# A change to a kernel

A Trainium2 kernel in raw Bass. Each change is traced through the code before it is run; then its result is given, and at the end why.

## The inputs

From the reference program:

~~~python
kernel_name = 'mk_cond_seq_d2_seqx_r2_d5aec8'
~~~

The reference program's inputs, by name, type and shape:

~~~text
x: float32 [2, 2048, 512]
cond_1024: float32 [2, 512]
mask_BxSxSx11_ik0: int32 [2, 2048, 2048, 11]
L0_cond_W_self: float32 [512, 1024]
L0_cond_b_self: float32 [512]
L0_cond_w_bias: float32 [11]
L0_cond_b_bias: float32 []
L0_cond_Wq: float32 [2, 512, 512]
L0_cond_bq: float32 [2, 512]
L0_cond_Wk: float32 [2, 512, 512]
L0_cond_bk: float32 [2, 512]
L0_cond_Wout: float32 [2, 16, 32, 512]
L0_cond_bout: float32 [2, 512]
L1_cond_Wqkv: float32 [512, 1536]
L1_cond_bqkv: float32 [1536]
L1_cond_Wproj: float32 [512, 512]
L1_cond_bproj: float32 [512]
L1_cond_W1: float32 [512, 2048]
L1_cond_b1: float32 [2048]
L1_cond_W2: float32 [2048, 512]
L1_cond_b2: float32 [512]
L1_cond_Wt: float32 [512, 3072]
L1_cond_bt: float32 [3072]
L1_cond_g1: float32 [512]
L1_cond_be1: float32 [512]
L1_cond_g2: float32 [512]
L1_cond_be2: float32 [512]
~~~

## The kernel

This version passes the check below. Parts that the changes do not touch are left out, as marked.

~~~python
import concourse.bass as bass
from concourse import mybir
from contextlib import ExitStack
import numpy as np
F32 = mybir.dt.float32
F32R = mybir.dt.float32r
I32 = mybir.dt.int32
ALU = mybir.AluOpType
ACT = mybir.ActivationFunctionType
AX = mybir.AxisListType
P = 128
B = 2
S = 2048
D = 512
DC = D // P
H = 16
HD = D // H
NONGT = 20
L = 11
HM = H * NONGT
HPC = P // HD
GM = HPC * NONGT
# ... lines 23 to 50 left out
def steps(eng, sem, first=0):
    count = [0]
    def link(ins):
        count[0] += 1
        ins.then_inc(sem, 1)
        eng.wait_ge(sem, first + count[0])
    return link
def raw(ap):
    return ap.bitcast(F32)
class Mem:
    def __init__(self, nc, ctx, tag):
        self.nc, self.ctx, self.tag, self.used = nc, ctx, tag, []
    def sb(self, name, shape, dt=F32):
        return self.ctx.enter_context(self.nc.sbuf_tensor(f"{self.tag}_{name}", shape, dt))
    def ps(self, name, shape=(P, 512), dt=F32):
        return self.ctx.enter_context(self.nc.psum_tensor(f"{self.tag}_{name}", list(shape), dt))
    def sem(self, name):
        self.used.append(self.nc.alloc_semaphore(f"{self.tag}_{name}"))
        return self.used[-1]
# ... lines 70 to 75 left out
    def sems(self, name, n):
        return [self.sem(f"{name}{i}") for i in range(n)]
def setup_phase(nc, io, keep):
    with ExitStack() as ctx:
        m = Mem(nc, ctx, "set")
        NB = S // 512
        cols, ident = keep["cols"], keep["ident"]
        WsT = m.sb("WsT", [P, 2 * DC, D])
        Wsn = m.sb("Wsn", [P, DC, D])
        WkT_Gs = m.sb("WkT_Gs", [P, 2 * DC * B * HM])
        WkT = WkT_Gs[:, 0:2 * DC * D].rearrange("p (d c n) -> p d c n", d=2, c=DC)
# ... lines 87 to 121 stand in the diff
        block = m.block()
        LW, VB, r4 = keep["LW"], keep["VB"], keep["r4"]
        def col(name, i=0, n=1):
            at = COLS[name][0] + i
            return cols[:, at:at + n]
# ... lines 127 to 132 stand in the diff
            sp.dma_start(ident[:], io["ident"]).then_inc(ld_small, 16)
            sp.dma_start(keep["floor4"][:], io["floor4"]).then_inc(ld_small, 16)
# ... lines 135 to 162 stand in the diff
                        at = 32 * (2 * k + b)
                        sp.dma_start(raw(r4[2 * k + h:2 * k + h + 1, b, :]), raw(row_parts[at:at + 1, h, :])).then_inc(st, 16)
            sp.wait_ge(cleared, 3)
            for b in range(B):
                for d in range(2):
                    sp.wait_ge(vp_ready, 2 * b + d + 1)
                    for r in range(HPC):
                        dst = VB[r * NONGT:(r + 1) * NONGT, b, d, :, r * HD:(r + 1) * HD]
# ... lines 171 to 190 stand in the diff
        def _(pool):
# ... lines 192 to 197 stand in the diff
            for b in range(B):
                pool.wait_ge(w1_ready, B)
                nc.gpsimd.tensor_tensor(LW[:, 1, b, :, 0:D], WsT[:, 0:DC, :], LW[:, 0, b, :, 0:D], ALU.subtract).then_inc(w1_ready, 1)
# ... lines 201 to 222 stand in the diff
                                                      qnz[:, j].rearrange("p b m -> p (b m)"), ALU.add, ALU.add)
            last.then_inc(sf_ready, 1)
            dve.wait_ge(kt_done, 1)
            for d in range(2):
                for j in range(DC):
# ... lines 228 to 234 stand in the diff
                last = nc.vector.tensor_copy(dst, src)
            last.then_inc(K_ready, 1)
            for n in range(16):
                d, fc, half = n // 8, n // 2 % 4, n % 2
                dve.wait_ge(G_done, n + 1)
# ... lines 240 to 257 stand in the diff
                scale = tp[:, 8 * k + DC:8 * k + 2 * DC, :].rearrange("p c b -> p b c")
                link(nc.vector.tensor_scalar_add(scale1[:, k], scale, 1.0))
                link(nc.vector.tensor_tensor(moda[:, k], scale1[:, k], g, ALU.mult))
                link(nc.vector.tensor_tensor(modb[:, k], scale1[:, k], be, ALU.mult))
# ... lines 262 to 303 stand in the diff
                    last = mm(pb[0][:, j * B:(j + 1) * B], WsT[:, DC + c, j * P:(j + 1) * P], cond_v[:, c, :], c == 0, c == DC - 1)
            last.then_inc(cq_done, 1)
            for j in range(DC):
# ... lines 307 to 337 stand in the diff
                for j in range(DC):
                    for c in range(DC):
                        last = mm(pb[3][:, (d * DC + j) * 40:(d * DC + j + 1) * 40], WkT[:, d, c, j * P:(j + 1) * P],
                                  sf20[:, c, :], c == 0, c == DC - 1)
            last.then_inc(kt_done, 1)
            pe.wait_ge(ld_q, 32)
            pe.wait_ge(K_ready, 1)
            for n in range(16):
                d, fc, half = n // 8, n // 2 % 4, n % 2
                if n >= 2:
                    pe.wait_ge(G_ready, n - 1)
                for k in range(2):
                    j = 2 * half + k
# ... lines 351 to 387 stand in the diff
                    for ic in range(DC):
# ... lines 389 to 395 stand in the diff
    with ExitStack() as ctx:
        m = Mem(nc, ctx, "gat")
        NT = B * S // P
        NB = S // P
        LW, VB, r4, ident = keep["LW"], keep["VB"], keep["r4"], keep["ident"]
        MW = 2 * NONGT * L
        xT = [m.sb(f"xT{i}", [P, DC, P]) for i in range(2)]
        xs = [m.sb(f"xs{i}", [P, 2, DC, P], F32R) for i in range(2)]
        xrow = [m.sb(f"xrow{i}", [P, D]) for i in range(2)]
# ... lines 405 to 410 left out
        count = m.sb("count", [P, 2 * NONGT])
        vb = m.sb("vb", [P, 2 * NONGT])
        neg = m.sb("neg", [P, 2 * NONGT])
        open_ = m.sb("open", [P, 2 * NONGT])
        bias = m.sb("bias", [P, 2 * NONGT])
        aff = m.sb("aff", [P, 2, HM])
        prob = m.sb("prob", [P, 2, HM])
        top = m.sb("top", [P, 2 * H])
        total = m.sb("total", [P, 2 * H])
        wT = m.sb("wT", [GM, 2, DC * P])
# ... lines 421 to 425 left out
        ones_ready = m.sem("ones_ready")
        loaded = m.sems("loaded", 2)
        row_loaded = m.sems("row_loaded", 2)
        stored = m.sems("stored", 2)
        x_split, x_part, mask_ready, mask_part = [m.sem(x) for x in ("x_split", "x_part", "mask_ready", "mask_part")]
        n_done, n_ready, aff_done, aff_read, sub_ready, exp_ready = [
            m.sem(x) for x in ("n_done", "n_ready", "aff_done", "aff_read", "sub_ready", "exp_ready")]
        sf_done, w_ready, wT_done, wT_ready, att_done, x1_ready, mask_read, dv = [
            m.sem(x) for x in ("sf_done", "w_ready", "wT_done", "wT_ready", "att_done", "x1_ready", "mask_read", "dv")]
        block = m.block()
        xT_v = io["xT"].rearrange("b (c p) n -> p c b n", p=P)
        def per_batch(eng, body):
            for b in range(B):
                tiles(eng, NB, 2, lambda t, s: body(t + b * NB, s, b, t))
        @block.sync
        def _(sp):
            def load(t, s, b, tb):
                sp.dma_start(xT[s][:], xT_v[:, :, b, bass.ds(tb * P, P)]).then_inc(loaded[s], 16)
                sp.dma_start(msk[s][:], io["mask"][bass.ds(t * P, P), :]).then_inc(loaded[s], 16)
            def load_row(t, s):
                sp.dma_start(xrow[s][:], io["x"][bass.ds(t * P, P), :]).then_inc(row_loaded[s], 16)
            def store(t, s):
                sp.wait_ge(x1_ready, t + 1)
                sp.dma_start(io["x1_d"][bass.ds(t * P, P), :], x1[s][:]).then_inc(stored[s], 16)
# ... lines 450 to 468 left out
        def _(pool):
# ... lines 470 to 472 left out
            def body(t, s, b, tb):
# ... lines 474 to 478 left out
                nc.gpsimd.tensor_tensor(xs[s][:, 0], xT[s][:], zeros[:].to_broadcast([P, DC, P]), ALU.add).then_inc(x_part, 1)
                nc.gpsimd.tensor_copy(mf[s][:], msk[s][:]).then_inc(mask_part, 1)
                pool.wait_ge(x_part, t + 1)
                nc.gpsimd.tensor_tensor(xs[s][:, 1], xT[s][:], xs[s][:, 0], ALU.subtract).then_inc(x_split, 1)
                pool.wait_ge(mask_part, t + 1)
                nc.gpsimd.tensor_tensor(mw[s][:], mf[s][:], keep["wl_bc"][:], ALU.mult).then_inc(mask_ready, 1)
            per_batch(pool, body)
        @block.scalar
        def _(act):
            def body(t, s, b, tb):
# ... lines 489 to 493 left out
                nc.scalar.activation(wT[:], p_wT[0:GM], ACT.Identity).then_inc(wT_ready, 1)
            per_batch(act, body)
        @block.vector
        def _(dve):
            NL = 6
            def mask_terms(t, s, first):
                link = steps(dve, dv, first)
                dve.wait_ge(mask_ready, t + 1)
                nc.vector.tensor_reduce(count[:], mf[s][:].rearrange("p (k l) -> p k l", l=L), AX.X, ALU.add)
                nc.vector.tensor_reduce(vb[:], mw[s][:].rearrange("p (k l) -> p k l", l=L), AX.X, ALU.add).then_inc(mask_read, 1)
# ... lines 504 to 507 left out
            def row_flags(t, s):
                dve.wait_ge(n_done, t + 1)
                nc.vector.tensor_scalar(n4[s][:], p_n[0:4, 0:P], 0.0, keep["floor4"][:], ALU.not_equal, ALU.max).then_inc(n_ready, 1)
            def rest(t, s):
# ... lines 512 to 515 left out
                nc.vector.scalar_tensor_tensor(x1[s][:], p_sf[s][:], 0.0, xrow[s][:], ALU.max, ALU.add).then_inc(x1_ready, 1)
            mask_terms(0, 0, 0)
            row_flags(0, 0)
            def body(t, s, b, tb):
                link = steps(dve, dv, t * NL + 2)
# ... lines 521 to 528 left out
                nc.vector.tensor_tensor(a4, p_aff[:, :, 0:HM].rearrange("p d (h m) -> p d h m", m=NONGT),
                                        heads(open_[:]), ALU.mult).then_inc(aff_read, 1)
# ... lines 531 to 533 left out
                nc.vector.tensor_tensor(a4, a4, of_head(top[:]), ALU.subtract).then_inc(sub_ready, 1)
                if before(t, NT - 1):
                    mask_terms(t + 1, 1 - s, t * NL + 4)
                link = steps(dve, dv, t * NL + (6 if before(t, NT - 1) else 4))
# ... lines 538 to 541 left out
                nc.vector.tensor_tensor(p4, p4, of_head(total[:]), ALU.mult).then_inc(w_ready, 1)
# ... lines 543 to 608 left out
        last = nc.vector.bn_stats(stats[:, nt, :], x[:, nt, :])
# ... lines 610 to 612 left out
        last = nc.vector.bn_aggr(mv[:, nt, :], stats[:, nt, :])
# ... lines 614 to 623 left out
NORM_LINKS = 8
def qkv_phase(nc, io, keep):
    with ExitStack() as ctx:
        m = Mem(nc, ctx, "qkv")
        NCH = B * S // 512
        cols, ident, modA, modB = keep["cols"], keep["ident"], keep["modA"], keep["modB"]
# ... lines 630 to 647 left out
        var_ready, root_ready, xn_ready, tr_done, h_hi, h_lo = [
# ... lines 649 to 724 left out
        def _(dve):
            def norm(i, s):
                link = steps(dve, dv, i * NORM_LINKS)
# ... lines 728 to 795 left out
def attention_phase(nc, io, keep):
    with ExitStack() as ctx:
        m = Mem(nc, ctx, "att")
        NG = B * H // 2
        MT = S // P
        ST = 2 * MT
        KD = 3 * HD
# ... lines 803 to 805 left out
        U = 2
# ... lines 807 to 815 left out
        ident = keep["ident"]
# ... lines 817 to 819 left out
        ones = m.sb("ones", [P, HD])
# ... lines 821 to 831 left out
        loaded, v_loaded, o_stored = m.sems("loaded", U), m.sems("v_loaded", 2), m.sem("o_stored")
        cleared, s_done, exp_done, m_done, m_read = [m.sem(x) for x in ("cleared", "s_done", "exp_done", "m_done", "m_read")]
        top_ready, nm_hi, step_done, added, o_copied = [
            m.sem(x) for x in ("top_ready", "nm_hi", "step_done", "added", "o_copied")]
        z_packed, inverted, z_kept = [m.sem(x) for x in ("z_packed", "inverted", "z_kept")]
        top_rows = m.sems("top_rows", U)
        first_sent, sent = m.sems("first_sent", 2), m.sems("sent", 2)
        head_loaded = m.sems("head_loaded", 2)
        weights_early, first_o, first_z = m.sem("weights_early"), m.sem("first_o"), m.sem("first_z")
# ... lines 841 to 887 left out
        def load_part(eng, g, i):
            k, at = g % U, slice(g % 2 * S, (g % 2 + 1) * S)
            if i < 3:
                dst, src = qs[k][i * HD:(i + 1) * HD], q_v[(0, 0, 1)[i], g // 2, :, :, at]
            else:
                dst, src = ks[k][(i - 3) * HD:(i - 2) * HD], k_v[(0, 1, 0)[i - 3], g // 2, :, :, at]
            eng.dma_start(raw(dst), src).then_inc(loaded[k], 16)
        def load_head(eng, h):
            for i in range(6):
                if i < 3:
                    dst, src = qs[0][i * HD:(i + 1) * HD, h], q_v[(0, 0, 1)[i], 0, :, h, 0:S]
                else:
                    dst, src = ks[0][(i - 3) * HD:(i - 2) * HD, h], k_v[(0, 1, 0)[i - 3], 0, :, h, 0:S]
                eng.dma_start(raw(dst), src).then_inc(head_loaded[h], 16)
# ... lines 902 to 905 left out
        def _(sp):
# ... lines 907 to 911 left out
            def rows(n):
                g, half = divmod(n, 2)
                sp.wait_ge(m_read, turn(n) + 1)
                for w in range(2):
                    for h in range(2):
                        row = qs[g % U][KD + w:KD + w + 1, h, half * (S // 2):(half + 1) * (S // 2)]
                        sp.dma_start(raw(row).rearrange("a (t n) -> a t n", n=P),
                                     raw(nm[h * 8:(h + 1) * 8, w, :])).then_inc(top_rows[g % U], 16)
            def store(n):
                g, half = divmod(n, 2)
# ... lines 922 to 932 left out
            def pack(n):
                sp.wait_ge(exp_done, turns_of[n] + 1)
                for c in range(4):
                    row = zs[c * HD:c * HD + 1, :].rearrange("a (i x) -> a i x", x=16)
                    sp.dma_start(packed[c * HD:(c + 1) * HD, :], row).then_inc(z_packed, 16)
            def keep_inverted(n):
                g, half = divmod(n, 2)
                sp.wait_ge(inverted, n + 1)
                for h in range(2):
                    sp.dma_start(z_v[g // 2, h, g % 2, half], packed[h * 64:(h + 1) * 64, :]).then_inc(z_kept, 16)
            load_head(sp, 0)
            load_head(sp, 1)
            load_v(0)
            load(1)
            load_v(1)
            rows(0)
# ... lines 949 to 955 stand in the diff
                    store(n - 1)
                send_first(n)
                if n >= 1:
                    pack(n - 1)
                    keep_inverted(n - 1)
                if n + 1 < 2 * NG:
                    rows(n + 1)
                if n == 2 * NG - 2:
# ... lines 964 to 971 left out
            sp.wait_ge(weights_early, 16 * (DC + B + 1))
# ... lines 973 to 975 left out
        def _(pool):
            nc.gpsimd.memset(ones[:], 1.0).then_inc(cleared, 1)
            for k in range(U):
                pool.wait_ge(cleared, 1 + k)
                nc.gpsimd.memset(raw(ks[k][KD:KD + 2]), 1.0).then_inc(cleared, 1)
            pool.wait_ge(cleared, 1 + U)
            def send(n, i, j):
# ... lines 983 to 988 left out
                nc.gpsimd.dma_start(gathered[i][:], prob[step % PR][:], accum_op=ALU.add).then_inc(sent[i], 16)
            for g in range(NG):
                for half in range(2):
                    n = g * 2 + half
                    for i in range(1, NA + 1):
# ... lines 994 to 1005 left out
                        nc.gpsimd.tensor_tensor(acc[half][:], old[:], new[:], ALU.add).then_inc(added, 1)
# ... lines 1007 to 1009 left out
        def _(act):
# ... lines 1011 to 1027 left out
            def copy(n):
# ... lines 1029 to 1031 left out
                nc.scalar.activation(oc[:], pO[:], ACT.Identity).then_inc(o_copied, 1)
            def copy_sums(n):
# ... lines 1034 to 1037 left out
                nc.scalar.activation(zs[:], pS[at % 3][:], ACT.Identity).then_inc(exp_done, 1)
# ... lines 1039 to 1063 left out
        def _(dve):
# ... lines 1065 to 1073 left out
            def parts(n):
                turned = bank(turn(n))[0:MT, 0:P]
# ... lines 1076 to 1079 left out
                nc.vector.tensor_copy(nm[:, 0, :], turned).then_inc(nm_hi, 1)
                dve.wait_ge(nm_hi, n + 1)
                nc.vector.tensor_tensor(nm[:, 1, :], turned, nm[:, 0, :], ALU.subtract).then_inc(m_read, 1)
# ... lines 1083 to 1187 left out
    at = bass.ds(i * 512, 512)
# ... lines 1189 to 1191 left out
def proj_phase(nc, io, keep):
    with ExitStack() as ctx:
        m = Mem(nc, ctx, "prj")
        NCH = B * S // 512
        ident, modA, modB = keep["ident"], keep["modA"], keep["modB"]
        stage, bp, gate = keep["p_stage"], keep["p_bp"], keep["p_gate"]
# ... lines 1198 to 1224 left out
        NB = NCH // B
# ... lines 1226 to 1305 left out
        def _(pool):
# ... lines 1307 to 1311 left out
            def low(i, s):
                pool.wait_ge(o_hi, DC + i)
                nc.gpsimd.tensor_tensor(os_[s][:, 1], of[s][:], os_[s][:, 0], ALU.subtract).then_inc(o_lo, 1)
            nc.gpsimd.memset(raw(ones2[:]), 1.0).then_inc(ones_ready, 1)
            for c in range(DC):
                nc.gpsimd.tensor_tensor(of[0][:, c, :], of[0][:, c, :], zr[0][:, c, :], ALU.mult).then_inc(o_scaled, 1)
            for c in range(DC):
                pool.wait_ge(o_hi, c + 1)
                nc.gpsimd.tensor_tensor(os_[0][:, 1, c, :], of[0][:, c, :], os_[0][:, 0, c, :], ALU.subtract).then_inc(o_lo, 1)
            scale(1, 1)
            def body(i, s):
# ... lines 1323 to 1326 left out
                if i == 0:
                    pool.wait_ge(w_lo, DC)
                    nc.gpsimd.tensor_tensor(scaled[:], stage[:], gate[1][:].unsqueeze(1).to_broadcast([P, DC, D]), ALU.mult).then_inc(late_scaled, 1)
                if i == 1:
                    pool.wait_ge(late_hi, 1)
                    nc.gpsimd.tensor_tensor(W[1][:, 1], scaled[:], W[1][:, 0], ALU.subtract).then_inc(late_w, 1)
# ... lines 1333 to 1335 left out
        def _(dve):
            for c in range(DC):
                nc.vector.tensor_tensor(scaled[:, c, :], stage[:, c, :], gate[0][:], ALU.mult).then_inc(w_scaled, 1)
            for c in range(DC):
                dve.wait_ge(w_hi, c + 1)
                nc.vector.tensor_tensor(W[0][:, 1, c, :], scaled[:, c, :], W[0][:, 0, c, :], ALU.subtract).then_inc(w_lo, 1)
            for b in range(B):
                nc.vector.tensor_tensor(bias_row[:, b, :], bp[0:1, :], gate[b][0:1, :], ALU.mult).then_inc(bias_ready, 1)
# ... lines 1344 to 1346 left out
            for b in range(B):
                dve.wait_ge(bias_ready, B + b + 1)
                nc.vector.tensor_tensor(bias_lo[:, b, :], bias_row[:, b, :], bias_hi[:, b, :], ALU.subtract).then_inc(bias_split, 1)
            def body(i, s):
                link = steps(dve, dv, i * 6)
                for nt in range(4):
                    n = i * 4 + nt
                    row = x2[s][:, nt, :]
# ... lines 1355 to 1359 left out
                    nc.vector.tensor_tensor(row, pp[nt][:], xr[s][:, nt, :], ALU.add).then_inc(x2_ready, 1)
                    dve.wait_ge(x2_ready, n + 1)
                    nc.vector.bn_stats(stats[:, nt, :], row).then_inc(stats_done, 1)
# ... lines 1363 to 1377 left out
                nc.vector.scalar_tensor_tensor(shift[:], rp, -1.0, mv[:, :, 0], ALU.mult, ALU.mult).then_inc(rows_ready, 1)
# ... lines 1379 to 1381 left out
        def _(pe):
# ... lines 1383 to 1412 left out
            def body(i, s):
# ... lines 1414 to 1416 left out
                for c in range(DC):
# ... lines 1418 to 1420 left out
                    for nt in range(4):
                        last = nc.tensor.transpose(pT[n % 3][:, nt * P:(nt + 1) * P], xn[:, nt, c * P:(c + 1) * P], ident[:])
# ... lines 1423 to 1425 left out
def mlp_phase(nc, io, keep):
    with ExitStack() as ctx:
        m = Mem(nc, ctx, "mlp")
        NCH = B * S // 512
        cols = keep["cols"]
# ... lines 1431 to 1433 left out
        gate = [m.sb(f"gate{i}", [P, D]) for i in range(2)]
# ... lines 1435 to 1442 left out
        w_loaded, b_loaded, w_hi, w_lo = m.sems("w_loaded", 2), m.sem("b_loaded"), m.sem("w_hi"), m.sem("w_lo")
        h_loaded, x_loaded, g_loaded, stored = m.sems("h_loaded", 2), m.sems("x_loaded", 2), m.sems("g_loaded", 2), m.sems("stored", 4)
        h_hi, h_lo = m.sem("h_hi"), m.sem("h_lo")
        u_done, u_hi, u_lo, u_used, a_done, a_read, gated, y_ready = [
            m.sem(x) for x in ("u_done", "u_hi", "u_lo", "u_used", "a_done", "a_read", "gated", "y_ready")]
# ... lines 1448 to 1455 left out
            first = j // 2 + 2
            return (first, first + 1) if isinstance(i, int) and i == 0 and j % 4 == 1 and first < NP else ()
        @block.sync
        def _(sp):
            def load_h(i, c):
                if c >= 2 or at_least(i, 1):
                    sp.wait_ge(h_lo, i * 4 + c - 1)
                sp.dma_start(hf[c % 2][:], io["h2_d"][c * P:(c + 1) * P, bass.ds(i * 512, 512)]).then_inc(h_loaded[c % 2], 16)
# ... lines 1464 to 1470 stand in the diff
                if n >= 2:
                    sp.wait_ge(w_lo, n - 1)
                at = slice(n // 2 * 512, (n // 2 + 1) * 512)
                src = io["W1"][:, at] if n % 2 == 0 else io["W2"][at, :]
                src = src.rearrange("(a p) d -> p a d", p=P)
                sp.dma_start(xr[n % 2][:], src).then_inc(w_loaded[n % 2], 16)
                if n == 0:
                    load_h(0, 2)
                    load_h(0, 3)
                if n == 1:
                    sp.dma_start(b2[:], io["rows"][7:8, :].to_broadcast([P, D])).then_inc(b_loaded, 16)
# ... lines 1482 to 1486 left out
            def body(i, s):
# ... lines 1488 to 1493 left out
                for nt in range(4):
                    sp.wait_ge(y_ready, i * 4 + nt + 1)
                    sp.dma_start(io["out"][bass.ds(i * 512 + nt * P, P), :], y[nt][:]).then_inc(stored[nt], 16)
# ... lines 1497 to 1502 left out
        def _(act):
            def split_high(n):
                act.wait_ge(w_loaded[n % 2], 16 * (n // 2 + 1))
                nc.scalar.activation(piece(n)(0), xr[n % 2][:], ACT.Identity).then_inc(w_hi, 1)
            def h_high(i, s, c):
                act.wait_ge(h_loaded[c % 2], (i * 2 + c // 2 + 1) * 16)
                nc.scalar.activation(hs[s][:, 0, c, :], hf[c % 2][:], ACT.Identity).then_inc(h_hi, 1)
# ... lines 1510 to 1534 left out
        def _(pool):
            def body(i, s):
                for c in range(DC):
                    pool.wait_ge(h_hi, i * 4 + c + 1)
                    nc.gpsimd.tensor_tensor(hs[s][:, 1, c, :], hf[c % 2][:], hs[s][:, 0, c, :], ALU.subtract).then_inc(h_lo, 1)
            tiles(pool, NCH, 2, body)
        @block.vector
        def _(dve):
            def split_low(n):
                dve.wait_ge(w_hi, n + 1)
                nc.vector.tensor_tensor(piece(n)(1), xr[n % 2][:], piece(n)(0), ALU.subtract).then_inc(w_lo, 1)
# ... lines 1546 to 1548 left out
            def low(n, j):
                dve.wait_ge(u_hi, n + 1)
                nc.vector.tensor_tensor(us[j % 2][:, 1, :], tu[j % 2][:], us[j % 2][:, 0, :], ALU.subtract).then_inc(u_lo, 1)
            def outputs(i, s):
                dve.wait_ge(x_loaded[s], (i - s) * 8 + 16)
                dve.wait_ge(g_loaded[s], (i - s) * 8 + 16)
                for nt in range(4):
# ... lines 1556 to 1558 left out
                    nc.vector.tensor_tensor(y[nt][:], pa[nt][:], b2[:], ALU.add).then_inc(a_read, 1)
                for nt in range(4):
                    dve.wait_ge(a_read, i * 4 + nt + 1)
                    nc.vector.tensor_tensor(y[nt][:], y[nt][:], gate[s][:], ALU.mult).then_inc(gated, 1)
                for nt in range(4):
                    dve.wait_ge(gated, i * 4 + nt + 1)
                    nc.vector.tensor_tensor(y[nt][:], y[nt][:], xr[s][:, nt, :], ALU.add).then_inc(y_ready, 1)
# ... lines 1566 to 1576 left out
        def _(pe):
            def hidden(i, s, j):
                n = i * MC + j
                if j == 0:
                    pe.wait_ge(h_lo, i * 4 + 4)
# ... lines 1582 to 1585 left out
                for q, (k, w) in enumerate(PASSES):
# ... lines 1587 to 1591 left out
            def body(i, s):
                for j in range(MC):
# ... lines 1594 to 1600 left out
                    for nt in range(4):
                        if j == 0 and at_least(i, 1):
                            pe.wait_ge(a_read, i * 4 + nt - 3)
                        for q, (k, w) in enumerate(PASSES):
                            last = nc.tensor.matmul(pa[nt][:], us[j % 2][:, k, nt * P:(nt + 1) * P], W2[:, w, j, :],
                                                    start=j + q == 0, stop=j == MC - 1 and q == 2)
                        if j == MC - 1:
                            last.then_inc(a_done, 1)
                    if j < MC - 1:
# ... lines 1610 to 1616 stand in the diff
    with ExitStack() as ctx:
        m = Mem(nc, ctx, "keep")
        keep = {"cols": m.sb("cols", [P, NCOLS]), "ident": m.sb("ident", [P, P]),
                "modA": m.sb("modA", [P, 2, B * S // 512 * DC]), "modB": m.sb("modB", [P, 2, B * S // 512 * DC])}
        with ExitStack() as early:
            e = Mem(nc, early, "graph")
            keep["floor4"] = e.sb("floor4", [4, 1])
            keep["wl_bc"] = e.sb("wl_bc", [P, 2 * NONGT * L])
            keep["bb"] = e.sb("bb", [P, 1])
            keep["LW"] = e.sb("LW", [P, 2, B, DC, D + 2 * HM], F32R)
            keep["VB"] = e.sb("VB", [GM, B, 2, DC, P])
            keep["r4"] = e.sb("r4", [4, B, D + 2 * HM], F32R)
# ... lines 1629 to 1632 left out
        with ExitStack() as early:
# ... lines 1634 to 1636 left out
            keep["p_gate"] = [e.sb(f"gate{b}", [P, D]) for b in range(B)]
# ... lines 1638 to 1645 left out
_OUT = [((B, S, D), "float32")]
def layouts(inp):
# ... lines 1648 to 1651 left out
    bqkv, bt = a["L1_cond_bqkv"], a["L1_cond_bt"]
    cols = np.concatenate([
# ... lines 1654 to 1656 left out
        columns(a["L1_cond_b1"]), columns(bt)], axis=1)
    rows = np.stack([a["L0_cond_b_self"], a["L0_cond_bout"][0], a["L0_cond_bout"][1], bt[2 * D:3 * D], bt[5 * D:6 * D],
                     bqkv[2 * D:], a["L1_cond_bproj"], a["L1_cond_b2"]])
    near = np.stack([mask[:, :, :NONGT, :], mask[:, :NONGT, :, :].swapaxes(1, 2)], axis=2)
# ... lines 1661 to 1676 left out
    io = {k: nc.dram_tensor(f"in_{k}", v.shape, mybir.dt.from_np(v.dtype), kind="ExternalInput").ap() for k, v in arrays.items()}
# ... lines 1678 to 1681 left out
~~~

## The check

Each version is built for the chip and then run in the instruction-level simulator with its race detector on. The run must end, and the outputs must be finite and agree with the reference within bounds. A version can fail by a data race, a semaphore race, a deadlock, NaN or inf, wrong values, a read of memory that it has not written, or a refusal by the build. The simulator fills memory that was never written with NaN and refuses most reads of bytes that still belong to an earlier tile.

## Change 1, to the kernel above

~~~diff
--- before.py
+++ after.py
@@ -87,35 +87,34 @@
         Gs = WkT_Gs[:].rearrange("p (d c b g) -> p d c b g", d=2, c=DC, b=B)
         Wq = m.sb("Wq", [P, 2, DC, D])
         WoT = Wq
-        Wt = [m.sb(f"Wt{i}", [P, DC, D]) for i in range(2)]
+        Wt = [m.sb(f"Wt{i}", [P, DC, D]) for i in range(3)]
         xT20 = m.sb("xT20", [P, DC, B, NONGT])
         e_cond = m.sb("e_cond", [P, DC * B])
-        silu = m.sb("silu", [P, DC, B])
-        silu_bc = m.sb("silu_bc", [P, B, DC, P])
-        gate_b = m.sb("gate_b", [P, 2, D])
-        gate0 = m.sb("gate0", [P, 2, D])
+        SILU, COND, CQ, SELF, BQ = 0, DC, DC + DC * B, DC + 2 * DC * B, 2 * DC + 2 * DC * B
+        pads = m.sb("pads", [P, BQ + 2 * DC, 32])
+        one3 = m.sb("one3", [3, 32])
+        gates = m.sb("gates", [64 + B, 2, D])
+        mod_rows = [m.sb("mod_rows", [P, D]), WsT[:, DC, :]]
         tp = m.sb("tp", [P, 4 * DC, B])
         scale1 = m.sb("scale1", [P, 2, B, DC])
         moda, modb = m.sb("moda", [P, 2, B, DC]), m.sb("modb", [P, 2, B, DC])
-        cq = m.sb("cq", [P, DC, B])
         qnz = m.sb("qnz", [P, DC, B, NONGT])
         sf20 = m.sb("sf20", [P, DC, B * NONGT])
         ones = m.sb("ones", [P, P])
         kt = m.sb("kt", [P, 2, DC, B * NONGT])
         Kblk = m.sb("Kblk", [P, 2, DC, B, GM])
         rows_in = m.sb("rows_in", [3, D])
-        row = m.sb("row", [P, D + 2 * HM])
         row_parts = m.sb("row_parts", [P, 2, D + 2 * HM], F32R)
-        vp = m.sb("vp", [P, D])
+        vp = WsT[:, DC + 1, :]
         pb = [m.ps(f"pb{i}") for i in range(8)]
         ld_small, ld_w, ld_k, ld_q, ld_o = [m.sem(x) for x in ("ld_small", "ld_w", "ld_k", "ld_q", "ld_o")]
-        ld_t = m.sems("ld_t", 2)
+        ld_t = m.sems("ld_t", 3)
         st = m.sem("st")
-        e_ready, silu_ready, bc_ready, cleared = [m.sem(x) for x in ("e_ready", "silu_ready", "bc_ready", "cleared")]
-        piece_done, gate_done, gate_ready = [m.sem(x) for x in ("piece_done", "gate_done", "gate_ready")]
+        e_ready, silu_ready, pads_ready, cleared = [m.sem(x) for x in ("e_ready", "silu_ready", "pads_ready", "cleared")]
+        mod_done, mod_read, gate_ready, turned = [m.sem(x) for x in ("mod_done", "mod_read", "gate_ready", "turned")]
         cq_done, cq_ready, sf_done, sf_ready = [m.sem(x) for x in ("cq_done", "cq_ready", "sf_done", "sf_ready")]
         kt_done, K_ready, G_done, G_ready = [m.sem(x) for x in ("kt_done", "K_ready", "G_done", "G_ready")]
-        row_done, row_ready, parts_ready = [m.sem(x) for x in ("row_done", "row_ready", "parts_ready")]
+        row_done, row_hi, parts_ready = [m.sem(x) for x in ("row_done", "row_hi", "parts_ready")]
         h_done, h_hi, h_lo, vp_done, vp_ready = [m.sem(x) for x in ("h_done", "h_hi", "h_lo", "vp_done", "vp_ready")]
         dv = m.sem("dv")
         w1_ready = m.sem("w1_ready")
@@ -127,6 +126,11 @@
         cond_v = col("cond", 0, B * DC).rearrange("p (c b) -> p c b", b=B)
         bt = COLS["bt"][0]
         tp_chunks = [0, 1, 2, 3, 4, 5, 6, 7, 12, 13, 14, 15, 16, 17, 18, 19]
+        def width(n):
+            return HM if n else D
+        def part(n):
+            at = D + (n - 1) * HM if n else 0
+            return slice(at, at + width(n))
         @block.sync
         def _(sp):
             sp.dma_start(cols[:], io["cols"]).then_inc(ld_small, 16)
@@ -135,28 +139,23 @@
             sp.dma_start(keep["wl_bc"][:], io["wl"][0:1, 0:2 * NONGT * L].to_broadcast([P, 2 * NONGT * L])).then_inc(ld_small, 16)
             sp.dma_start(keep["bb"][:], io["wl"][0:1, 2 * NONGT * L:2 * NONGT * L + 1].to_broadcast([P, 1])).then_inc(ld_small, 16)
             sp.dma_start(rows_in[:], io["rows"][0:3, :]).then_inc(ld_small, 16)
-            for k in range(2):
-                sp.dma_start(gate_b[:, k, :], io["rows"][3 + k:4 + k, :].to_broadcast([P, D])).then_inc(ld_small, 16)
             sp.dma_start(WsT[:], io["WselfT"].rearrange("(c p) n -> p c n", p=P)).then_inc(ld_w, 16)
             for b in range(B):
                 sp.dma_start(xT20[:, :, b, :], io["xT"][b, :, 0:NONGT].rearrange("(c p) n -> p c n", p=P)).then_inc(ld_w, 16)
-            wt_v = io["Wt"].rearrange("(c p) n -> p c n", p=P)
-            for n in range(2):
-                sp.dma_start(Wt[n][:], wt_v[:, :, n * D:(n + 1) * D]).then_inc(ld_t[n], 16)
             sp.dma_start(WkT, io["WkT"].rearrange("d (c p) n -> p d c n", p=P)).then_inc(ld_k, 16)
             sp.dma_start(Wq[:], io["Wq"].rearrange("d (c p) n -> p d c n", p=P)).then_inc(ld_q, 16)
             sp.dma_start(Wsn[:], io["Wself"][:, 0:D].rearrange("(c p) n -> p c n", p=P)).then_inc(ld_q, 16)
-            for n in range(2, 6):
-                sp.wait_ge(piece_done, n - 1)
-                sp.dma_start(Wt[n % 2][:], wt_v[:, :, n * D:(n + 1) * D]).then_inc(ld_t[n % 2], 16)
+            for k in range(2):
+                sp.dma_start(gates[64:64 + B, k, :], io["rows"][3 + k:4 + k, :].to_broadcast([B, D])).then_inc(ld_o, 16)
+            wt_v = io["Wt"].rearrange("(c p) n -> p c n", p=P)
+            for n in range(3):
+                sp.dma_start(Wt[n][:], wt_v[:, :, n * D:(n + 1) * D]).then_inc(ld_t[n], 16)
             sp.wait_ge(G_done, 16)
             sp.dma_start(WoT[:], io["WoutT"].rearrange("d (c p) n -> p d c n", p=P)).then_inc(ld_o, 16)
-            sp.wait_ge(gate_ready, 4)
-            for k in range(2):
-                for b in range(B):
-                    for n in range(b * NB, (b + 1) * NB):
-                        sp.dma_start(io["gate_d"][k, n], (gate_b if b else gate0)[:, k, :]).then_inc(st, 16)
-            sp.wait_ge(parts_ready, 1)
+            sp.wait_ge(mod_done, 1)
+            for n in range(3, 6):
+                sp.dma_start(Wt[n - 3][:], wt_v[:, :, n * D:(n + 1) * D]).then_inc(ld_t[n - 3], 16)
+            sp.wait_ge(parts_ready, 3)
             for b in range(B):
                 for k in range(2):
                     for h in range(2):
@@ -171,20 +170,27 @@
                         at = 32 * (2 * b + d)
                         src = vp[at:at + NONGT, :].rearrange("p (j q) -> p j q", q=P)[:, :, r * HD:(r + 1) * HD]
                         sp.dma_start(dst, src).then_inc(st, 16)
-            sp.wait_ge(st, 16 * (4 * NB + 8 + 16))
+            for k in range(2):
+                sp.wait_ge(gate_ready, k + 1)
+                for b in range(B):
+                    sp.dma_start(io["gate_d"][k, b * NB:(b + 1) * NB], gates[64 + b:64 + b + 1, k, :].unsqueeze(1).to_broadcast([1, NB, D])).then_inc(st, 16)
+            sp.wait_ge(st, 16 * (2 * B + 8 + 16))
         @block.scalar
         def _(act):
-            act.wait_ge(ld_small, 16 * 8)
+            act.wait_ge(ld_small, 16 * 6)
             nc.scalar.activation(e_cond[:], col("cond", 0, B * DC), ACT.Exp, scale=-1.0).then_inc(e_ready, 1)
+            for n in range(3):
+                act.wait_ge(row_done, n + 1)
+                nc.scalar.activation(row_parts[:, 0, part(n)], pb[n][:, 0:width(n)], ACT.Identity).then_inc(row_hi, 1)
+            act.wait_ge(vp_done, 1)
             for n in range(4):
-                act.wait_ge(vp_done, n + 1)
-                nc.scalar.activation(vp[32 * n:32 * n + NONGT, :], pb[2 + n % 2][32 * n:32 * n + NONGT, :], ACT.Identity).then_inc(vp_ready, 1)
+                nc.scalar.activation(vp[32 * n:32 * n + NONGT, :], pb[3][32 * n:32 * n + NONGT, :], ACT.Identity).then_inc(vp_ready, 1)
             n = 0
             for b in range(B):
                 for d in range(2):
                     for ic in range(DC):
                         act.wait_ge(h_done, n + 1)
-                        nc.scalar.activation(LW[:, 0, b, ic, D + d * HM:D + (d + 1) * HM], pb[n % 2][:, 0:HM],
+                        nc.scalar.activation(LW[:, 0, b, ic, D + d * HM:D + (d + 1) * HM], pb[6 + n % 2][:, 0:HM],
                                              ACT.Identity).then_inc(h_hi, 1)
                         n += 1
         @block.gpsimd
@@ -192,6 +198,10 @@
             nc.gpsimd.memset(VB[:], 0.0).then_inc(cleared, 1)
             nc.gpsimd.memset(Kblk[:], 0.0).then_inc(cleared, 1)
             nc.gpsimd.memset(ones[:], 1.0).then_inc(cleared, 1)
+            nc.gpsimd.memset(pads[:], 0.0).then_inc(cleared, 1)
+            nc.gpsimd.memset(one3[:], 0.0).then_inc(cleared, 1)
+            pool.wait_ge(cleared, 5)
+            nc.gpsimd.memset(one3[:, 0:1], 1.0).then_inc(cleared, 1)
             pool.wait_ge(ld_w, 16 * 3)
             for b in range(B):
                 nc.gpsimd.tensor_copy(LW[:, 0, b, :, 0:D], WsT[:, 0:DC, :]).then_inc(w1_ready, 1)
@@ -201,22 +211,24 @@
         @block.vector
         def _(dve):
             link = steps(dve, dv)
-            dve.wait_ge(ld_small, 16 * 8)
+            dve.wait_ge(ld_small, 16 * 6)
             dve.wait_ge(e_ready, 1)
             link(nc.vector.tensor_scalar_add(e_cond[:], e_cond[:], 1.0))
             link(nc.vector.reciprocal(e_cond[:], e_cond[:]))
-            nc.vector.tensor_tensor(silu[:], cond_v, e_cond[:].rearrange("p (c b) -> p c b", b=B), ALU.mult).then_inc(silu_ready, 1)
-            dve.wait_ge(silu_ready, 1)
-            for b in range(B):
-                nc.vector.tensor_copy(silu_bc[:, b], silu[:, :, b:b + 1].to_broadcast([P, DC, P])).then_inc(bc_ready, 1)
+            dve.wait_ge(cleared, 6)
+            silu_v = pads[:, SILU:SILU + DC, 0:B]
+            nc.vector.tensor_tensor(silu_v, cond_v, e_cond[:].rearrange("p (c b) -> p c b", b=B), ALU.mult).then_inc(silu_ready, 1)
+            nc.vector.tensor_copy(pads[:, COND:COND + DC * B, 0], col("cond", 0, DC * B)).then_inc(pads_ready, 1)
+            nc.vector.tensor_copy(pads[:, SELF:SELF + DC, 0], col("b_self", 0, DC)).then_inc(pads_ready, 1)
+            nc.vector.tensor_copy(pads[:, BQ:BQ + 2 * DC, 0], col("bq", 0, 2 * DC)).then_inc(pads_ready, 1)
             dve.wait_ge(cq_done, 1)
-            nc.vector.tensor_copy(cq[:], pb[0][:, 0:DC * B].rearrange("p (j b) -> p j b", b=B)).then_inc(cq_ready, 1)
+            nc.vector.tensor_copy(pads[:, CQ:CQ + DC * B, 0], pb[0][:, 0:DC * B]).then_inc(cq_ready, 1)
             dve.wait_ge(cq_ready, 1)
             dve.wait_ge(sf_done, 1)
             for j in range(DC):
                 for b in range(B):
                     last = nc.vector.tensor_scalar(qnz[:, j, b, :], pb[2][:, b * NONGT:(b + 1) * NONGT], 0.0,
-                                                   cq[:, j, b:b + 1], ALU.not_equal, ALU.mult)
+                                                   pads[:, CQ + j * B + b, 0:1], ALU.not_equal, ALU.mult)
             link(last)
             for j in range(DC):
                 last = nc.vector.scalar_tensor_tensor(sf20[:, j, :], pb[1][:, j * 40:(j + 1) * 40], col("b_self", j),
@@ -228,7 +240,6 @@
                     last = nc.vector.tensor_scalar(kt[:, d, j, :], pb[3][:, (d * DC + j) * 40:(d * DC + j + 1) * 40],
                                                    col("bk", d * DC + j), SCALE, ALU.add, ALU.mult)
             link(last)
-            dve.wait_ge(cleared, 3)
             for r in range(HPC):
                 dst = Kblk[r * HD:(r + 1) * HD, :, :, :, r * NONGT:(r + 1) * NONGT].rearrange("p d j b m -> p (d j) b m")
                 src = kt[r * HD:(r + 1) * HD].rearrange("p d j (b m) -> p (d j) b m", m=NONGT)
@@ -240,18 +251,25 @@
                 dst = Gs[:, d, fc].rearrange("p b (j g) -> p j b g", g=GM)[:, 2 * half:2 * half + 2]
                 src = pb[4 + n % 2][:, 0:4 * GM].rearrange("p (j b g) -> p j b g", j=2, b=B)
                 nc.vector.tensor_copy(dst, src).then_inc(G_ready, 1)
-            dve.wait_ge(piece_done, 2)
-            dve.wait_ge(gate_done, 1)
-            nc.vector.tensor_tensor(gate0[:, 0, :], pb[3][:], gate_b[:, 0, :], ALU.add).then_inc(gate_ready, 1)
-            dve.wait_ge(piece_done, 3)
-            nc.vector.tensor_tensor(gate_b[:, 0, :], pb[7][:], gate_b[:, 0, :], ALU.add).then_inc(gate_ready, 1)
-            dve.wait_ge(piece_done, 5)
-            for n, ch in enumerate(tp_chunks):
-                last = nc.vector.tensor_scalar(tp[:, n, :], pb[6][:, n * B:(n + 1) * B], cols[:, bt + ch:bt + ch + 1], None, ALU.add)
-            link(last)
+            dve.wait_ge(mod_done, 1)
+            nc.vector.tensor_copy(mod_rows[0][0:96, :], pb[6][0:96, :]).then_inc(mod_read, 1)
+            dve.wait_ge(ld_o, 32)
+            nc.vector.tensor_tensor(gates[64:64 + B, 0, :], pb[6][64:64 + B, :], gates[64:64 + B, 0, :], ALU.add).then_inc(gate_ready, 1)
+            for n in range(3):
+                dve.wait_ge(row_hi, n + 1)
+                nc.vector.tensor_tensor(row_parts[:, 1, part(n)], pb[n][:, 0:width(n)], row_parts[:, 0, part(n)], ALU.subtract).then_inc(parts_ready, 1)
+            dve.wait_ge(mod_done, 2)
+            nc.vector.tensor_copy(mod_rows[1][0:96, :], pb[7][0:96, :]).then_inc(mod_read, 1)
+            nc.vector.tensor_tensor(gates[64:64 + B, 1, :], pb[7][64:64 + B, :], gates[64:64 + B, 1, :], ALU.add).then_inc(gate_ready, 1)
+            def column(n):
+                ch = tp_chunks[n]
+                w, j = divmod(ch, DC)
+                at = j * P + 32 * (w % 3)
+                src = pb[4 + w // 3][:, at:at + B]
+                return nc.vector.tensor_scalar(tp[:, n, :], src, cols[:, bt + ch:bt + ch + 1], None, ALU.add)
             def per_chunk(ap):
                 return ap.unsqueeze(2).to_broadcast([P, B, S // 512, DC])
-            for k in range(2):
+            def modulation(k):
                 g = col("g", k * DC, DC).unsqueeze(1).to_broadcast([P, B, DC])
                 be = col("be", k * DC, DC).unsqueeze(1).to_broadcast([P, B, DC])
                 shift = tp[:, 8 * k:8 * k + DC, :].rearrange("p c b -> p b c")
@@ -262,42 +280,25 @@
                 link(nc.vector.tensor_tensor(modb[:, k], modb[:, k], shift, ALU.add))
                 for full, small in ((keep["modA"], moda), (keep["modB"], modb)):
                     nc.vector.tensor_copy(full[:, k].rearrange("p (b n c) -> p b n c", b=B, c=DC), per_chunk(small[:, k]))
-            dve.wait_ge(gate_done, 2)
-            nc.vector.tensor_tensor(gate0[:, 1, :], pb[3][:], gate_b[:, 1, :], ALU.add).then_inc(gate_ready, 1)
-            dve.wait_ge(piece_done, 6)
-            nc.vector.tensor_tensor(gate_b[:, 1, :], pb[7][:], gate_b[:, 1, :], ALU.add).then_inc(gate_ready, 1)
-            for b in range(B):
-                dve.wait_ge(row_done, 6 * b + 6)
-                q, e = slice(32 * b, 32 * b + 1), slice(64 + 32 * b, 64 + 32 * b + 1)
-                nc.vector.tensor_copy(row[q, 0:D], pb[0][q, :])
-                nc.vector.tensor_copy(row[e, 0:D], pb[3][e, :])
-                for d in range(2):
-                    at = slice(D + d * HM, D + (d + 1) * HM)
-                    nc.vector.tensor_copy(row[q, at], pb[1 + d][q, 0:HM])
-                    last = nc.vector.tensor_copy(row[e, at], pb[4 + d][e, 0:HM])
-                last.then_inc(row_ready, 1)
-            dve.wait_ge(row_ready, 2)
-            for k in range(4):
-                at = slice(32 * k, 32 * k + 1)
-                last = nc.vector.tensor_copy(row_parts[at, 0, :], row[at, :])
-            link(last)
-            for k in range(4):
-                at = slice(32 * k, 32 * k + 1)
-                last = nc.vector.tensor_tensor(row_parts[at, 1, :], row[at, :], row_parts[at, 0, :], ALU.subtract)
-            last.then_inc(parts_ready, 1)
             n = 0
             for b in range(B):
                 for d in range(2):
                     for ic in range(DC):
                         dve.wait_ge(h_hi, n + 1)
                         at = slice(D + d * HM, D + (d + 1) * HM)
-                        nc.vector.tensor_tensor(LW[:, 1, b, ic, at], pb[n % 2][:, 0:HM], LW[:, 0, b, ic, at], ALU.subtract).then_inc(h_lo, 1)
+                        nc.vector.tensor_tensor(LW[:, 1, b, ic, at], pb[6 + n % 2][:, 0:HM], LW[:, 0, b, ic, at], ALU.subtract).then_inc(h_lo, 1)
+                        if n == 0:
+                            dve.wait_ge(turned, 8)
+                        last = column(n)
+                        if n % 8 == 7:
+                            link(last)
+                            modulation(n // 8)
                         n += 1
         @block.tensor
         def _(pe):
             def mm(out, a, b, first, last):
                 return nc.tensor.matmul(out, a, b, start=first, stop=last)
-            pe.wait_ge(ld_small, 16 * 8)
+            pe.wait_ge(ld_small, 16 * 6)
             pe.wait_ge(ld_w, 16 * 3)
             for j in range(DC):
                 for c in range(DC):
@@ -307,31 +308,17 @@
                 for c in range(DC):
                     mm(pb[1][:, j * 40:(j + 1) * 40], WsT[:, c, j * P:(j + 1) * P],
                        xT20[:, c].rearrange("p b m -> p (b m)"), c == 0, c == DC - 1)
-            pe.wait_ge(cleared, 3)
+            pe.wait_ge(cleared, 6)
             for c in range(DC):
                 last = mm(pb[2][:, 0:40], ones[:], xT20[:, c].rearrange("p b m -> p (b m)"), c == 0, c == DC - 1)
             last.then_inc(sf_done, 1)
-            def modulation():
-                pe.wait_ge(silu_ready, 1)
-                pe.wait_ge(bc_ready, 2)
-                for n in range(6):
-                    pe.wait_ge(ld_t[n % 2], 16 * (n // 2 + 1))
-                    if n % 3 < 2:
-                        for j in range(DC):
-                            at = (n - n // 3) * DC + j
-                            for c in range(DC):
-                                last = mm(pb[6][:, at * B:(at + 1) * B], Wt[n % 2][:, c, j * P:(j + 1) * P],
-                                          silu[:, c, :], c == 0, c == DC - 1)
-                        last.then_inc(piece_done, 1)
-                    else:
-                        if n == 5:
-                            pe.wait_ge(gate_ready, 2)
-                        for b in range(B):
-                            for c in range(DC):
-                                last = mm(pb[7 if b else 3][:], silu_bc[:, b, c, :], Wt[n % 2][:, c, :], c == 0, c == DC - 1)
-                            if b == 0:
-                                last.then_inc(gate_done, 1)
-                        last.then_inc(piece_done, 1)
+            def modulation(out, ns):
+                for n in ns:
+                    pe.wait_ge(ld_t[n % 3], 16 * (n // 3 + 1))
+                for c in range(DC):
+                    for n in ns:
+                        last = mm(out[n % 3 * 32:n % 3 * 32 + 32, :], pads[:, SILU + c, :], Wt[n % 3][:, c, :], c == 0, c == DC - 1)
+                last.then_inc(mod_done, 1)
             pe.wait_ge(ld_k, 16)
             pe.wait_ge(sf_ready, 1)
             for d in range(2):
@@ -351,37 +338,42 @@
                     last = mm(pb[4 + n % 2][:, k * 2 * GM:(k + 1) * 2 * GM], Wq[:, d, j, fc * P:(fc + 1) * P],
                               Kblk[:, d, j].rearrange("p b g -> p (b g)"), True, True)
                 last.then_inc(G_done, 1)
-            modulation()
+            pe.wait_ge(silu_ready, 1)
+            modulation(pb[6], range(3))
             pe.wait_ge(G_ready, 16)
             pe.wait_ge(cq_ready, 1)
-            pe.wait_ge(gate_ready, 4)
-            for b in range(B):
-                q, e = slice(32 * b, 32 * b + 1), slice(64 + 32 * b, 64 + 32 * b + 1)
-                if b:
-                    pe.wait_ge(row_ready, b)
+            pe.wait_ge(pads_ready, 3)
+            for c in range(DC):
+                for b in range(B):
+                    q, e = slice(32 * b, 32 * b + 32), slice(64 + 32 * b, 96 + 32 * b)
+                    last = mm(pb[0][q, :], pads[:, COND + c * B + b, :], WsT[:, DC + c, :], c == 0, c == DC - 1)
+                    if c == 0:
+                        mm(pb[0][e, :], one3[:], rows_in[:], True, True)
+            last.then_inc(row_done, 1)
+            for d in range(2):
                 for c in range(DC):
-                    last = mm(pb[0][q, :], cond_v[:, c, b:b + 1], WsT[:, DC + c, :], c == 0, c == DC - 1)
+                    for b in range(B):
+                        q, e = slice(32 * b, 32 * b + 32), slice(64 + 32 * b, 96 + 32 * b)
+                        mm(pb[1 + d][q, 0:HM], pads[:, CQ + c * B + b, :], Gs[:, d, c, b, :], c == 0, c == DC - 1)
+                        mm(pb[1 + d][e, 0:HM], pads[:, SELF + c, :], Gs[:, d, c, b, :], c == 0, c == DC - 1)
+                for j in range(DC):
+                    for b in range(B):
+                        e = slice(64 + 32 * b, 96 + 32 * b)
+                        last = nc.tensor.matmul(pb[1 + d][e, j * GM:(j + 1) * GM], pads[:, BQ + d * DC + j, :], Kblk[:, d, j, b, :],
+                                                start=False, stop=True, skip_group_check=True)
                 last.then_inc(row_done, 1)
-                mm(pb[3][e, :], ones[0:3, 0:1], rows_in[:], True, True).then_inc(row_done, 1)
-                for d in range(2):
-                    for c in range(DC):
-                        last = mm(pb[1 + d][q, 0:HM], cq[:, c, b:b + 1], Gs[:, d, c, b, :], c == 0, c == DC - 1)
-                    last.then_inc(row_done, 1)
-                    for c in range(DC):
-                        mm(pb[4 + d][e, 0:HM], col("b_self", c), Gs[:, d, c, b, :], c == 0, c == DC - 1)
-                    for j in range(DC):
-                        last = nc.tensor.matmul(pb[4 + d][e, j * GM:(j + 1) * GM], col("bq", d * DC + j), Kblk[:, d, j, b, :],
-                                                start=False, stop=True, skip_group_check=True)
-                    last.then_inc(row_done, 1)
-            pe.wait_ge(row_ready, 2)
-            pe.wait_ge(ld_o, 16)
-            for n in range(4):
-                b, d = n // 2, n % 2
-                if n >= 2:
-                    pe.wait_ge(vp_ready, n - 1)
-                for c in range(DC):
-                    last = mm(pb[2 + n % 2][32 * n:32 * n + NONGT, :], sf20[:, c, b * NONGT:(b + 1) * NONGT], WoT[:, d, c, :], c == 0, c == DC - 1)
-                last.then_inc(vp_done, 1)
+            pe.wait_ge(ld_o, 48)
+            for c in range(DC):
+                for n in range(4):
+                    b, d = n // 2, n % 2
+                    last = mm(pb[3][32 * n:32 * n + NONGT, :], sf20[:, c, b * NONGT:(b + 1) * NONGT], WoT[:, d, c, :], c == 0, c == DC - 1)
+            last.then_inc(vp_done, 1)
+            modulation(pb[7], range(3, 6))
+            for w in range(2):
+                pe.wait_ge(mod_read, w + 1)
+                for j in range(DC):
+                    nc.tensor.transpose(pb[4 + w][:, j * P:j * P + 96], mod_rows[w][0:96, j * P:(j + 1) * P], ident[0:96, 0:96]).then_inc(turned, 1)
+            pe.wait_ge(gate_ready, 2)
             n = 0
             for b in range(B):
                 for d in range(2):
@@ -389,7 +381,7 @@
                         if n >= 2:
                             pe.wait_ge(h_lo, n - 1)
                         for c in range(DC):
-                            last = mm(pb[n % 2][:, 0:HM], Wsn[:, c, ic * P:(ic + 1) * P], Gs[:, d, c, b, :], c == 0, c == DC - 1)
+                            last = mm(pb[6 + n % 2][:, 0:HM], Wsn[:, c, ic * P:(ic + 1) * P], Gs[:, d, c, b, :], c == 0, c == DC - 1)
                         last.then_inc(h_done, 1)
                         n += 1
 def graph_phase(nc, io, keep):
@@ -949,7 +941,7 @@
             for c in range(DC):
                 sp.dma_start(keep["p_stage"][:, c, :], io["Wproj"][c * P:(c + 1) * P, :]).then_inc(weights_early, 16)
             for b in range(B):
-                sp.dma_start(keep["p_gate"][b][:], io["gate_d"][0, b * (S // 512)]).then_inc(weights_early, 16)
+                sp.dma_start(keep["p_gate"][b][:], io["gate_d"][0, b * (S // 512):b * (S // 512) + 1].to_broadcast([P, D])).then_inc(weights_early, 16)
             sp.dma_start(keep["p_bp"][:], io["rows"][6:7, :].to_broadcast([P, D])).then_inc(weights_early, 16)
             for n in range(2 * NG):
                 if n >= 1:
@@ -1464,7 +1456,7 @@
             def load_x(i, s):
                 at = bass.ds(i * 512, 512)
                 sp.dma_start(xr[s][:], io["x2_d"][at, :].rearrange("(n p) d -> p n d", p=P)).then_inc(x_loaded[s], 16)
-                sp.dma_start(gate[s][:], io["gate_d"][1, bass.ds(i, 1)].rearrange("a p d -> (a p) d")).then_inc(g_loaded[s], 16)
+                sp.dma_start(gate[s][:], io["gate_d"][1, bass.ds(i, 1)].to_broadcast([P, D])).then_inc(g_loaded[s], 16)
             load_h(0, 0)
             load_h(0, 1)
             for n in range(NP):
@@ -1610,7 +1602,7 @@
                         last.then_inc(u_used, 1)
             tiles(pe, NCH, 2, body)
 def build(nc, io, upto=9):
-    for name, shape, dt in [("x1_d", (B * S, D), F32), ("gate_d", (2, B * S // 512, P, D), F32),
+    for name, shape, dt in [("x1_d", (B * S, D), F32), ("gate_d", (2, B * S // 512, D), F32),
                             ("qk_d", (2, 2, D, B * S), F32), ("v_d", (B * S, D), F32),
                             ("o_d", (D, B * S), F32), ("z_d", (H, B * S), F32), ("x2_d", (B * S, D), F32), ("h2_d", (D, B * S), F32)]:
         io[name] = nc.dram_tensor(name, shape, dt, kind="Internal").ap()
~~~

### Trace

1. Hunks in order.
   - Setup buffers: `Wt` grows to three. `pads`, `one3`, `gates`, `mod_rows` are new. `vp` and `mod_rows[1]` alias `WsT[:, DC+1]` and `WsT[:, DC]`. Semaphores are renamed and `ld_t` becomes three.
   - SP: `ld_small` has six loads. Two `gates` loads go on `ld_o`, ahead of `WoT` on the same `ld_o`. Wt pieces 3..5 load after `mod_done`. Gate stores are broadcast.
   - ACT: splits `row_parts` high, copies `vp` from pb[3], reads h in pb[6], pb[7].
   - Pool: clears `pads` and `one3`.
   - DVE: fills `pads`, adds gates, splits low rows, builds `tp` from transposes.
   - PE: 32-wide stationary operands, quadrant outputs, transposes into pb[4], pb[5].
   - Later phases: `gate_d` becomes (2, 8, D), read by broadcast.

2. Space. Removed per partition: 32 + 4096 + 4096 + 4096 + 32 + 4608 + 2048 = 19008 bytes. Added: 8192 + 4096 (`pads`, 32 × 32 × 4) + 128 + 4096 + 2048 = 18560. The total shrinks by 448 bytes.

3. `ld_small` counts: cols, ident, floor4, wl_bc, bb, rows_in make six, and all three engines wait for `16 * 6`. The count agrees.

4. Can `pads` be read before its zeros and values? Pool clears VB, Kblk, ones, pads, one3 (cleared 5), then writes `one3[:, 0:1]` (6). DVE waits `cleared, 6` before writing silu. PE waits `cleared, 6`, then `silu_ready`, `cq_ready` and `pads_ready, 3` before each use. DVE's dropped `cleared, 3` before Kblk is covered by that earlier wait. SP's `cleared, 3` needs only VB, the first memset of one queue.

5. `pads` indices: COND=4, CQ=12, SELF=20, BQ=24, total 32. CQ + c*B + b matches pb[0] column j*B + b; cond uses the same (c b) order. `qnz` takes a [P, 1] scalar from column 0, which is legal.

6. First modulation: for c = 0..3 and n = 0..2 the outputs are pb[6] partitions 0:32, 32:64, 64:96. Interleaved groups share a bank, so does `start` at c = 0 of n = 1 erase n = 0? The Trainium skill's PSUM page says the clear covers bank × written quadrants and that groups in different quadrants are independent. Each group owns one quadrant, so sums survive.

7. Row matmuls: pb[0] quadrants 0..3 are all written at 32 rows, so ACT's read of 128 partitions finds written data; pb[1], pb[2] have 320 written columns. The bq matmuls with `start=False` add onto the e quadrants over 4 × 80 columns. `row_done` goes 1, 2, 3. ACT reads pb[n], and DVE subtracts after `row_hi, n + 1`, so those two do not touch a bank together. Earlier contents of pb[0], pb[1], pb[2] were consumed before `cq_ready` and `sf_ready`. The rows land at 32*(2k+b), as SP's `at` expects.

8. Aliases in WsT: the last reads of chunks DC..DC+3 are the pb[0] row matmuls. ACT writes `vp` after `vp_done`, and DVE writes `mod_rows[1]` after `mod_done, 2`; both signals sit on later matmuls, and matmuls complete in order. Pool reads only chunks 0:DC. No overlap remains.

9. Wt reload: SP waits `mod_done, 1`, set by the last matmul of c = 3, n = 2, so all three slots are free. PE then waits `ld_t[n % 3]` for 32; each of those semaphores has one DMA in flight at a time.

10. Transposes: `mod_read` 1 and 2 gate them; pb[4], pb[5] are free by `G_ready, 16`. Column n reads at j*128 + 32*(w % 3), with w = 0, 1, 3, 4. `turned` reaches 8. PE waits `gate_ready, 2` before overwriting pb[6], pb[7], and both gate adds and copies precede that on DVE.

11. Is there a cycle? PE's second modulation needs SP's loads after `mod_done, 1`; before these SP waits only `G_done, 16`. DVE's `turned` wait sits after h_lo 0, and PE issues transposes before h. No cycle appears.

12. Gate stores: src is [1, 4, D] onto [4, D]; `pack` already pairs a [1, i, 16] source with a 2-D destination. `st` totals 4 + 8 + 16 = 28 DMAs, equal to `2 * B + 8 + 16`. The readers broadcast one [1, D] row of `gate_d`.

13. `ld_o`: SP issues `gates[64:64 + B, k, :]` for k = 0, 1, each `.then_inc(ld_o, 16)`, and later `sp.dma_start(WoT[:], ...).then_inc(ld_o, 16)` after `sp.wait_ge(G_done, 16)`. PE waits 48, the total. DVE waits `dve.wait_ge(ld_o, 32)` and then adds into gates k = 0. Can 32 come from other than the two gate loads? G_done 16 rests on `ld_q`, `ld_k`, K_ready and G_ready; none includes `ld_o`.

14. DVE's preceding `mod_done, 1` rests on `ld_t` and silu. It does not hold WoT back: WoT is released by G_done 16, which PE reaches before the first modulation. So WoT may be in flight on the same semaphore when DVE tests for 32.

15. Does the shared SP queue order them? The Trainium skill's DMA page says completion is not FIFO per issuing engine, and that two in-flight DMAs sharing a semaphore can pass an intermediate wait. Here 16 increments from one gate load and 16 from WoT can meet 32. Nothing printed keeps WoT's increments out of that count. The second gate add, k = 1, relies on the same wait.

16. In practice the gate rows are tiny and issued early, so values would most likely be right; the fault is in ordering. It is structural: DVE's 32-wait is unordered with the third increment.

17. Forecast: shapes, banks, space and indices hold. The fault expected first is the `ld_o` wait at 32, which increments of the `WoT` load can help to meet. A semaphore race ranks first. What could spare it is a checker that treats one queue's DMAs as completing in order.

Verdict before the run: it fails with a semaphore race (chance of passing: 27 in 100).

### Result

The version failed with a semaphore race.

~~~text
SemaphoreRace: DVE (I-254) waits for semaphore $104 set_ld_o >= 32, which can be met by SP (I-64) (incremented it to 16), SP (I-65) (incremented it to 32) and also by SP (I-65) (incremented it to 32), SP (I-70) (incremented it to 48): on hardware the wait may pass after either.
~~~

## Trying a fix

Step 15 found it: $104 is `set_ld_o`, I-254 is DVE's wait for 32, I-64 and I-65 are the gate loads, and I-70 is the `WoT` load. The gate loads need a semaphore of their own, which leaves `ld_o` at 16.

~~~diff
--- before.py
+++ after.py
@@ -108,5 +108,5 @@
         vp = WsT[:, DC + 1, :]
         pb = [m.ps(f"pb{i}") for i in range(8)]
-        ld_small, ld_w, ld_k, ld_q, ld_o = [m.sem(x) for x in ("ld_small", "ld_w", "ld_k", "ld_q", "ld_o")]
+        ld_small, ld_w, ld_k, ld_q, ld_o, ld_g = [m.sem(x) for x in ("ld_small", "ld_w", "ld_k", "ld_q", "ld_o", "ld_g")]
         ld_t = m.sems("ld_t", 3)
         st = m.sem("st")
@@ -147,5 +147,5 @@
             sp.dma_start(Wsn[:], io["Wself"][:, 0:D].rearrange("(c p) n -> p c n", p=P)).then_inc(ld_q, 16)
             for k in range(2):
-                sp.dma_start(gates[64:64 + B, k, :], io["rows"][3 + k:4 + k, :].to_broadcast([B, D])).then_inc(ld_o, 16)
+                sp.dma_start(gates[64:64 + B, k, :], io["rows"][3 + k:4 + k, :].to_broadcast([B, D])).then_inc(ld_g, 16)
             wt_v = io["Wt"].rearrange("(c p) n -> p c n", p=P)
             for n in range(3):
@@ -254,5 +254,5 @@
             dve.wait_ge(mod_done, 1)
             nc.vector.tensor_copy(mod_rows[0][0:96, :], pb[6][0:96, :]).then_inc(mod_read, 1)
-            dve.wait_ge(ld_o, 32)
+            dve.wait_ge(ld_g, 32)
             nc.vector.tensor_tensor(gates[64:64 + B, 0, :], pb[6][64:64 + B, :], gates[64:64 + B, 0, :], ALU.add).then_inc(gate_ready, 1)
             for n in range(3):
@@ -363,5 +363,5 @@
                                                 start=False, stop=True, skip_group_check=True)
                 last.then_inc(row_done, 1)
-            pe.wait_ge(ld_o, 48)
+            pe.wait_ge(ld_o, 16)
             for c in range(DC):
                 for n in range(4):
~~~

Only the two gate loads now raise `ld_g`, so 32 means that both have landed. PE reads `WoT` but not `gates`, so `ld_o` at 16 is the full count that it needs. The new risks are one more semaphore in setup and a second fault behind the stopped wait, in the row splits, the transposes or the broadcast gate stores. The trace found none there, so a pass is expected. Chance of passing: 83 in 100.

The patched version passed the check.

The run confirms that the patch cures the fault: `ld_g` counts just the two gate loads, `ld_o` just `WoT`, and each wait asks for its semaphore's full total. The patched version was not run on a chip. No overlap and no part of the change is given up; the cost is one more semaphore. The row splits, transposes and broadcast gate stores passed in the same run, and none was tested alone.

## Why change 1 failed

The deciding rule is in the Trainium skill's DMA page: completion is not FIFO per issuing engine, and an intermediate count shared by DMAs in flight does not show which bytes have landed. Before the change the `gate_b` loads counted towards the full `ld_small` total of `16 * 8`, and `WoT` was alone on `ld_o`.

The trace in hindsight. Steps 13 to 15 decided it, and what they say of the count at 32 holds. Recounting the 19008 and 18560 bytes, the six `ld_small` loads, `cleared` at 6, 32 `pads` slots, `turned` at 8 and 28 `st` DMAs gives the same numbers. The patched version keeps the accesses of steps 6 to 12, so under this check the quadrant-shared banks, the `WsT` aliases, the transposes and the broadcast gate stores are accepted; for a chip that pass settles nothing. Step 12 rested on an analogy with `pack` for its source shape, and step 16's "most likely be right" is a guess that no run shows.

To carry over. When a change adds DMAs to a semaphore that another DMA already increments, check every wait below the new total: unless something holds the later DMA back until that wait has passed, or until the DMAs that it counts have landed, its increments can stand in for a load that has not landed.
